# A change to a kernel

A Trainium2 kernel in raw Bass. Each change is traced through the code before it is run; then its result is given, and at the end why.

## The inputs

From the reference program:

~~~python
kernel_name = 'mk_recurrent_d4_jaxref_r8_984bf0'
~~~

The reference program's inputs, by name, type and shape:

~~~text
L0_attn_x: float32 [1, 2048, 128]
L0_attn_Wq: float32 [128, 128]
L0_attn_bq: float32 [128]
L0_attn_Wk: float32 [128, 128]
L0_attn_bk: float32 [128]
L0_attn_Wv: float32 [128, 128]
L0_attn_bv: float32 [128]
L0_attn_Wo: float32 [128, 128]
L0_attn_bo: float32 [128]
L0_ffn_weight: float32 [128, 128]
L0_ffn_aux_weight1: float32 [128, 128]
L0_ffn_aux_weight2: float32 [128, 128]
L0_ffn_bias: float32 [128]
L1_attn_Wq: float32 [128, 128]
L1_attn_bq: float32 [128]
L1_attn_Wk: float32 [128, 128]
L1_attn_bk: float32 [128]
L1_attn_Wv: float32 [128, 128]
L1_attn_bv: float32 [128]
L1_ffn_router_weight: float32 [32, 128]
L1_ffn_e_score_bias: float32 [32]
L1_ffn_gate_up_proj: float32 [32, 128, 128]
L1_ffn_down_proj: float32 [32, 128, 64]
L1_ffn_shared_gate_w: float32 [128, 128]
L1_ffn_shared_up_w: float32 [128, 128]
L1_ffn_shared_down_w: float32 [128, 128]
L2_attn_W_qkv: float32 [384, 128]
L2_attn_b_qkv: float32 [384]
L2_ffn_Wg: float32 [128, 24]
L2_ffn_W1: float32 [24, 128, 512]
L2_ffn_b1: float32 [24, 512]
L2_ffn_W2: float32 [24, 512, 128]
L2_ffn_b2: float32 [24, 128]
L2_ffn_ln_hid_w: float32 [4, 512]
L2_ffn_ln_hid_b: float32 [4, 512]
L2_ffn_ln_out_w: float32 [128]
L2_ffn_ln_out_b: float32 [128]
L3_attn_qw: float32 [128, 128]
L3_attn_kw: float32 [128, 128]
L3_attn_vw: float32 [128, 128]
L3_attn_ow: float32 [128, 128]
L3_ffn_Wr: float32 [128, 8]
L3_ffn_br: float32 [8]
L3_ffn_W1: float32 [8, 128, 512]
L3_ffn_b1: float32 [8, 512]
L3_ffn_W2: float32 [8, 512, 128]
L3_ffn_b2: float32 [8, 128]
~~~

## The kernel

This version passes the check below. Parts that the changes do not touch are left out, as marked.

~~~python
from contextlib import ExitStack
import concourse.bass as bass
import numpy as np
from concourse import mybir
F32, BF16, I32 = mybir.dt.float32, mybir.dt.bfloat16, mybir.dt.int32
ALU, ACT, AX = mybir.AluOpType, mybir.ActivationFunctionType, mybir.AxisListType
T = 2048
D = 128
P = 128
NT = T // P
BLK = 512
NB = T // BLK
TPB = BLK // P
HEADS = 16
HD = D // HEADS
PARTS = 3
PRODUCTS = (3, 3, 1)
STK = sum(PRODUCTS) * HD
HALF = 64
# ... lines 20 to 28 left out
class Chain:
    def __init__(self, engine, sem):
        self.engine, self.sem, self.n = engine, sem, 0
# ... lines 32 to 35 left out
class Stage:
    def __init__(self, nc, tag):
        self.nc, self.tag, self.ctx, self.sems = nc, tag, ExitStack(), []
# ... lines 39 to 45 left out
    def sb(self, name, shape, dt=F32):
        return self.ctx.enter_context(self.nc.sbuf_tensor(f"{self.tag}_{name}", list(shape), dt))
    def ps(self, name, shape, dt=F32):
        return self.ctx.enter_context(self.nc.psum_tensor(f"{self.tag}_{name}", list(shape), dt))
    def sem(self, name):
        sem = self.nc.alloc_semaphore(f"{self.tag}_{name}")
        self.sems.append(sem)
        return sem
# ... lines 54 to 58 left out
    for _ in range(3):
# ... lines 60 to 86 left out
class Norm:
    def __init__(self, K, S, layer, pT):
        self.K, self.layer, self.pT = K, layer, pT
        self.mv = S.sb("norm_mv", [P, NT, 2])
        self.var, self.rstd, self.tmp = (S.sb(f"norm_{n}", [P, NT]) for n in ("var", "rstd", "tmp"))
        self.order, self.normed, self.turned, self.kept = (
            S.sem(f"norm_{n}") for n in ("order", "normed", "turned", "kept"))
# ... lines 94 to 97 left out
    def dve(self, dve):
        K, mv = self.K, self.mv
        chain = Chain(dve, self.order)
        if self.layer == 0:
            for t in range(NT):
                last = dve.bn_stats(K.stats[:, t, :], K.x[:, t, :])
            chain(last)
        for t in range(NT):
            last = dve.bn_aggr(mv[:, t, :], K.stats[:, t, :])
# ... lines 107 to 126 left out
class Top1Routing:
    def __init__(self, nc, K, S, logits_bank, places_bank):
        E, SH = L3_E, [P, NT, L3_E]
        self.K = K
        self.raw, self.shifted, self.gates, self.hit, self.cand, self.chosen, self.base, self.count, self.through = (
            S.sb(n, SH) for n in ("raw", "shifted", "gates", "hit", "cand", "chosen", "base", "count", "through"))
        self.ones_of = S.sb("ones_of", SH, BF16)
        self.none, self.total, self.idx, self.slot = (S.sb(n, [P, NT]) for n in ("none", "total", "idx", "slot"))
        self.fills, self.tiles_of, self.end, self.start = (
            S.sb("fills", [P, E, NT]), S.sb("tiles_of", [P, E]), S.sb("end", [P, E]), S.sb("start", [P, E]))
        self.behind, self.expert = S.sb("behind", [P, L3_TILES, E]), S.sb("expert", [P, L3_TILES])
        self.routed, self.exp_ready, self.exped, self.order, self.picked, self.located, self.counted = (
            S.sem(f"route_{n}") for n in ("routed", "exp_ready", "exped", "order", "picked", "located", "counted"))
        self.logits_bank, self.places_bank = logits_bank, places_bank
        self.logits = logits_bank[:, 0:NT * E].rearrange("p (t e) -> p t e", e=E)
        self.within, self.counts = (places_bank[:, n * NT * E:(n + 1) * NT * E].rearrange("p (t e) -> p t e", e=E)
                                    for n in range(2))
# ... lines 144 to 158 left out
    def dve_step(self, dve, i):
        K, E, SH = self.K, L3_E, [P, NT, L3_E]
# ... lines 161 to 188 left out
        if i == 3:
            dve.wait_ge(self.located, 1)
            chain(dve.tensor_copy(self.count[:, :, :], self.counts))
            for e in range(E):
                last = dve.tensor_tensor_scan(self.through[:, :, e], self.count[:, :, e], self.none[:, :], 0.0,
# ... lines 194 to 220 left out
def head_projections(nc, K, layer, wq, wk, wv=None, bq=None, bk=None, rope=None, first=(), loads=()):
    with Stage(nc, f"proj{layer}") as S:
# ... lines 223 to 301 left out
        def _(act):
# ... lines 303 to 311 left out
            for n in range(N + 1):
# ... lines 313 to 321 left out
                if n >= 1:
                    w, b = divmod(n - 1, NB)
                    act.wait_ge(r1, n)
                    part, left = parts[w][1][:, b * BLK:(b + 1) * BLK], rest[:, (n - 1) % 4, :]
# ... lines 326 to 336 left out
        def _(dve):
# ... lines 338 to 344 left out
            def turn(n):
                w, b = divmod(n, NB)
                cols = slice(b * BLK, (b + 1) * BLK)
                dve.wait_ge(projected, n + 1)
                chain(dve.tensor_tensor(swp[:, n % 2, :], ps_swap[:, n % 2, :], rope[3][:, cols], ALU.mult))
                if n >= 4:
                    dve.wait_ge(hi, n - 3)
                chain(dve.tensor_tensor(full[:, n % 4, :], pq[:, n % 4, :], rope[2][:, cols], ALU.mult))
                dve.tensor_tensor(full[:, n % 4, :], full[:, n % 4, :], swp[:, n % 2, :], ALU.add).then_inc(whole, 1)
            if rope:
                turn(0)
            for n in range(N + 1):
                if rope and n + 1 < N:
                    turn(n + 1)
                if n < N:
# ... lines 360 to 363 left out
                    part = parts[w][0][:, b * BLK:(b + 1) * BLK]
                    if rope:
                        dve.tensor_tensor(rest[:, n % 4, :], full[:, n % 4, :], part, ALU.subtract).then_inc(r1, 1)
                    else:
                        dve.scalar_tensor_tensor(rest[:, n % 4, :], pq[:, n % 4, :], (scale, 1.0)[w], part, ALU.mult,
                                                 ALU.subtract).then_inc(r1, 1)
                if n >= 1:
# ... lines 371 to 373 left out
                    if rope:
                        dve.tensor_tensor(parts[w][2][:, cols], rest[:, (n - 1) % 4, :], parts[w][1][:, cols],
                                          ALU.subtract).then_inc(lo, 1)
                    else:
                        dve.scalar_tensor_tensor(parts[w][2][:, cols], rest[:, (n - 1) % 4, :], (bias[:, :], bk)[w],
                                                 parts[w][1][:, cols], ALU.add, ALU.subtract).then_inc(lo, 1)
# ... lines 380 to 386 left out
def key_loads(K, h):
    for part, n in enumerate(PRODUCTS):
        at = sum(PRODUCTS[:part]) * HD
        yield at, at + n * HD, K.parts[1][h, part].unsqueeze(0).broadcast_to([n, HD, T])
def first_queries(K):
    for half in (0, HALF):
        for row, end, src in query_loads(K, 0):
            yield K.first_q[half + row:half + end, :], src
def first_keys(K, half):
    for row, end, src in key_loads(K, 0):
        yield K.first_k[half + row:half + end, :], src
def causal_plan(causal):
    def piece(u, b, second=False):
        return u, b, max(b * BLK, u * P if causal else 0), (b + 1) * BLK, second
    runs = []
    if causal:
        units = [[piece(u, b) for b in range(NB)] for u in range(4)]
# ... lines 404 to 410 stand in the diff
        each = 1 if causal else 2
        for k in range(0, len(blocks), each):
            runs.append((i, blocks[k:k + each], causal and k + each >= len(blocks)))
    return units, runs
def attention_heads(nc, K, layer, causal, scatter=None, spread=()):
    units, runs = causal_plan(causal)
    NU, ITEMS = len(units), len(runs)
    chunks = [(u, k) + piece for u, pieces in enumerate(units) for k, piece in enumerate(pieces)]
    NC = len(chunks)
    first_chunk = [NB * u for u in range(NU + 2)]
    ROUND = 3
    SLACK = 2
# ... lines 423 to 429 stand in the diff
                for u in range(NU)]
# ... lines 431 to 441 stand in the diff
        vh = [S.sb(f"vh{i}", [P, NT, SHIFT + VW]) for i in range(ROUND)]
# ... lines 443 to 450 stand in the diff
        max_parts = S.sb("max_parts", [P, P // NT, NT], BF16)
        max_rows = S.sb("max_rows", [PARTS * NT, P], BF16)
        pS = S.ps("pS", [P, RING, BLK])
        pM = S.ps("pM", [P, FILLED, BLK])
        pO = S.ps("pO", [P, BLK])
        preset, scored, exped, filled, taken, splitting, split, rows_in, v_in, used, ot_kept, zeroed = (
            S.sem(n) for n in ("preset", "scored", "exped", "filled", "taken", "splitting", "split", "rows_in", "v_in",
# ... lines 458 to 464 stand in the diff
        last_stored, others_stored = S.sem("last_stored"), S.sem("others_stored")
# ... lines 466 to 479 stand in the diff
                for row, end, src in query_loads(K, h):
                    yield qs[c % ROUND][half + row:half + end, :], src, stacked[c % ROUND]
                for row, end, src in key_loads(K, h):
                    yield ks[c % ROUND][half + row:half + end, :], src, stacked[c % ROUND]
        def split_max(queue, g):
# ... lines 485 to 498 stand in the diff
            for k, b in SECOND:
                queue.dma_start(K.head_more[h, :, (b - 2) * BLK:(b - 1) * BLK], ot[c][k * 32 + SHIFT:k * 32 + SHIFT + HD + 1, :])\
                     .then_inc(stored, 16)
        LAST = HEADS - 1
        def store_last(queue, turn):
            queue.wait_ge(ot_kept, LAST + 2)
            kept = ot[LAST % ROUND]
            pieces = [(K.head_out[LAST, :, b * BLK:(b + 1) * BLK], kept[b * 32:b * 32 + HD + 1, :]) for b in range(NB)]
            pieces += [(K.head_more[LAST, :, (b - 2) * BLK:(b - 1) * BLK], kept[k * 32 + SHIFT:k * 32 + SHIFT + HD + 1, :])
                       for k, b in SECOND]
            for dst, src in pieces[turn::2]:
# ... lines 510 to 519 stand in the diff
                        sp.wait_ge(scored, EVENTS * (ROUND * p + c) + 2 + 2 * i)
                        sp.dma_start(dst, src).then_inc(sem, 16)
                if causal and ROUND * p + c > 0:
# ... lines 523 to 531 stand in the diff
                    sp.dma_start(dst, src).then_inc(sem, 16)
            sp.wait_ge(K.first_stored[causal][1], 16 * PARTS)
            for dst, src in first_keys(K, 0):
                sp.dma_start(dst, src).then_inc(K.first_loaded[causal], 16)
            for w in range(2):
                for a in range(PARTS):
                    sp.dma_start(K.parts[w][1:, a, :, :], K.parts_made[w][a][HD:, :]).then_inc(others_stored, 16)
            sp.wait_ge(others_stored, 16 * 2 * PARTS)
            sp.wait_ge(ones_set[1], 1)
# ... lines 541 to 547 stand in the diff
                sp.wait_ge(ot_stored[c], 16 * STORES * len(range(c, LAST, ROUND)))
            if causal:
                store_last(sp, 0)
# ... lines 551 to 557 stand in the diff
            def take_v(p, c):
                h = ROUND * p + c
                if not isinstance(h, int) or h >= ROUND:
                    pool.wait_ge(ot_stored[c % ROUND], 16 * STORES * (p + c // ROUND))
                pool.tensor_copy(vh[c % ROUND][:, :, SHIFT:SHIFT + HD], K.v[:, :, bass.ds(h * HD, HD)]).then_inc(v_in, 1)
            def one_head(p, c):
                h = ROUND * p + c
# ... lines 565 to 575 stand in the diff
                u, k, _, b, c0, _, _ = chunks[n]
                at = k * BLK + c0 - b * BLK
                pool.wait_ge(exped, EVENTS * (ROUND * p + c) + place(p, c, n) + 2)
                pool.affine_select(probs[u % 2][:, at:at + P], probs[u % 2][:, at:at + P], [[1, P]], ALU.is_ge, 0.0, base=0,
                                   channel_multiplier=-1)\
                    .then_inc(masked, 1)
            def causal_head(p, c):
                h = ROUND * p + c
                for u in range(NU):
                    for n in diagonal[u]:
                        mask(p, c, n)
                    if u == 0 and exists(p, c + 1):
                        pool.wait_ge(used, NU * h + 2)
# ... lines 589 to 597 left out
            pool.wait_ge(K.first_stored[causal][1], 16 * PARTS)
            for dst, src in first_keys(K, HALF):
                pool.dma_start(dst, src).then_inc(K.first_by_pool[causal], 16)
            for i in range(1, ROUND):
                pool.memset(ks[i][HALF // 2:HALF, :], 1.0).then_inc(ones_set[i], 1)
# ... lines 603 to 606 left out
            for i in range(ROUND):
                pool.memset(vh[i][:, :, SHIFT + HD:SHIFT + HD + 1], 1.0).then_inc(v_preset, 1)
# ... lines 609 to 618 left out
        def _(pe):
            def bank_of(c, j, k):
                return (BLOCKS * c + before[j] + k) % FILLED
            def fill(p, c, j):
                n = BLOCKS * (ROUND * p + c) + before[j + 1]
                i, blocks, _ = runs[j]
                if j == 0:
                    loads = LOADS * (p + c // ROUND + 1) + (FIRST_LOADS - LOADS if c % ROUND == 0 else 0)
                    pe.wait_ge(stacked[c % ROUND], 16 * loads)
                    if (p, c) == (0, 0):
                        pe.wait_ge(K.first_by_pool[causal], 16 * FIRST_BY_POOL)
                if not isinstance(n, int) or n > FILLED:
                    pe.wait_ge(taken, n - FILLED)
                for k, (b, w) in enumerate(blocks):
                    rows = slice(HALF, HALF + STK)
# ... lines 634 to 644 stand in the diff
                h = ROUND * p + c
# ... lines 646 to 653 stand in the diff
                pe.matmul(pS[:, slot, 0:c1 - c0], ks[c % ROUND][rows, u * P:(u + 1) * P], qs[c % ROUND][rows, c0:c1],
                          start=True, stop=True).then_inc(scored, 1)
            def sum_unit(p, c, u):
                h = ROUND * p + c
                if u == 0:
                    pe.wait_ge(v_in, h + 1)
                    pe.wait_ge(ot_kept, h + 1)
                pe.wait_ge(exped, EVENTS * h + place(p, c, first_chunk[u + 1] - 1) + 2)
                if causal:
                    pe.wait_ge(masked, DIAGONAL * h + sum(len(those) for those in diagonal[:u + 1]))
                for k, (t, b, c0, c1, second) in enumerate(units[u]):
                    group = [n for n, ch in enumerate(chunks) if ch[1] == k]
                    at = 0 if second else SHIFT
# ... lines 667 to 671 left out
            def one_head(p, c):
                for u in range(NU):
                    sum_unit(p, c, u)
                    new = [(c + n // NC, n % NC) for n in range(first_chunk[u + 1] + RING, first_chunk[u + 2] + RING)]
                    new = [(d, n) for d, n in new if exists(p, d)]
                    todo = [(c + d, j) for d, j in ahead(u) if exists(p, c + d)]
                    if causal:
                        behind = [-(-(i + 1) * len(new) // (len(todo) + 1)) for i in range(len(todo))]
                    else:
                        behind = [1 + 2 * i for i in range(len(todo))]
                    for k in range(len(new) + 1):
                        for (d, j), at in zip(todo, behind):
                            if at == k:
# ... lines 685 to 711 stand in the diff
                e, slot = event
                act.wait_ge(scored, e + 1)
                act.activation(max_rows[:, :], pS[:, slot, :].bitcast(BF16)[0:PARTS * NT, 0:P], ACT.Copy)\
                   .then_inc(exped, 1)
            def keep_sums(h):
                act.wait_ge(used, NU * (h + 1) + 2)
                act.activation(ot[h % ROUND][:, :], pO[:, :], ACT.Copy).then_inc(ot_kept, 1)
            def one_head(p, c):
                h = ROUND * p + c
# ... lines 721 to 728 stand in the diff
                        act.wait_ge(used, NU * h + u + 1)
                    act.activation(probs[u % 2][:, k * BLK + c0 - b * BLK:(k + 1) * BLK], pS[:, slot, 0:c1 - c0], ACT.Exp)\
                       .then_inc(exped, 1)
            if feed:
                feed.act_all(act)
            if causal:
                act.activation(mask_end[:, BLK - P:BLK], K.neg_above[:, :], ACT.Copy).then_inc(masked_set, 1)
            act.activation(warm[:, :], K.x[:, 0, 0:1], ACT.Exp)
            keep_rows((0, 0))
# ... lines 738 to 743 stand in the diff
        @block.vector
        def _(dve):
            def take(p, c, j):
                g, n = ROUND * p + c, ITEMS * (ROUND * p + c) + j
                i, blocks, masked = runs[j]
                dve.wait_ge(filled, n + 1)
                at = [(BLOCKS * c + before[j] + k) % FILLED for k in range(len(blocks))]
                if not causal:
                    both = pM[:, at[0]:at[0] + 2, :]
                    dve.reduce_max(run_max[:, i, blocks[0][0] // 2:blocks[0][0] // 2 + 1], both.rearrange("p k c -> p (k c)"),
                                   AX.X).then_inc(taken, 2)
                else:
                    for (b, w), bank in zip(blocks, at):
                        if masked:
                            if BLOCKS * g + before[j] > TPB:
                                dve.wait_ge(taken, BLOCKS * g + before[j] - TPB + 1)
                            dve.tensor_tensor_reduce(masked_out[:, i % TPB, 0:w], pM[:, bank, 0:w], mask_end[:, BLK - w:BLK], 1.0,
# ... lines 761 to 780 stand in the diff
                        dve.tensor_copy(ot[c][:, :], pO[:, :]).then_inc(ot_kept, 1)
# ... lines 782 to 802 stand in the diff
    def __init__(self, K, S, ring, probs):
        self.K, self.ring, self.probs = K, ring, probs
        self.ffn, self.ffn_kept, self.tanhed, self.gate_kept, self.bias_gated = (
            S.sem(n) for n in ("ffn", "ffn_kept", "tanhed", "gate_kept", "bias_gated"))
    def pe_step(self, pe, m):
        K, ring = self.K, self.ring.shape[1]
        n, b = divmod(m, NB)
# ... lines 810 to 826 left out
    def act_all(self, act):
        K, ring = self.K, self.ring.shape[1]
        for m in range(self.STEPS):
# ... lines 830 to 832 left out
            if n < 2:
                act.activation(self.probs[n][:, cols], self.ring[:, m % ring, :], ACT.Copy).then_inc(self.ffn_kept, 1)
# ... lines 835 to 846 left out
    def pool_gate_bias(self, pool):
        K = self.K
        pool.wait_ge(self.gate_kept, NB)
        pool.tensor_tensor(K.xn[:, :, :], K.g[:, :, :], K.row["L0_attn_bo"].unsqueeze(1).broadcast_to([P, NT, D]), ALU.mult)\
            .then_inc(self.bias_gated, 1)
        pool.wait_ge(self.bias_gated, 1)
        pool.tensor_tensor(K.x[:, :, :], K.x[:, :, :], K.xn[:, :, :], ALU.add).then_inc(self.bias_gated, 1)
# ... lines 854 to 882 stand in the diff
        queue.wait_ge(self.last_inverted, 1)
        for b in range(turn, NB, 2):
            row = b * 32 + HD
            queue.dma_start(K.inv0[rows, b * BLK:(b + 1) * BLK],
                            self.inv_last[row:row + 1, :].unsqueeze(1).broadcast_to([1, HD, BLK]))\
# ... lines 888 to 897 stand in the diff
        pR = S.ps("pR", [P, NB, BLK])
        scaled, rows, order = (S.sem(n) for n in ("scaled", "rows", "order"))
        block = S.block()
        tiles = [slice(c * TPB, (c + 1) * TPB) for c in range(NB)]
        @block.tensor
# ... lines 903 to 911 left out
        def _(dve):
            chain = Chain(dve, order)
            for c in range(NB):
                cols = slice(c * BLK, (c + 1) * BLK)
                dve.wait_ge(K.last_in[c], 32)
                dve.tensor_tensor(sums[:, cols], sums[:, cols], inv[:, cols], ALU.mult).then_inc(scaled, 1)
# ... lines 918 to 927 left out
class Top6Routing:
    def __init__(self, nc, K, A, S):
        E = L1_E
        self.K, self.A = K, A
        self.shifted, self.gates, self.score, self.mask, self.hit = (
            S.sb(n, [P, NT, E]) for n in ("shifted", "gates", "score", "mask", "hit"))
        self.mx, self.total = S.sb("mx", [P, NT]), S.sb("total", [P, NT])
        self.top, self.place = S.sb("top", [P, NT, 8]), S.sb("place", [P, NT, 8])
        self.place_u = S.sb("place_u", [P, NT, 8], mybir.dt.uint32)
        self.combT = S.sb("combT", [E, T])
        (self.routed, self.exp_ready, self.exped, self.order, self.weighed, self.turned, self.comb_kept) = (
            S.sem(f"route_{n}") for n in (
                "routed", "exp_ready", "exped", "order", "weighed", "turned", "comb_kept"))
# ... lines 941 to 964 left out
    def dve_step(self, dve, i, bank):
        K, E = self.K, L1_E
# ... lines 967 to 984 left out
        if i == 2:
            for t in range(NT):
                last = dve.max(self.top[:, t, :], self.score[:, t, :])
            chain(last)
        if i == 3:
            for t in range(NT):
                last = dve.max_index(self.place_u[:, t, :], self.top[:, t, :], self.score[:, t, :])
# ... lines 992 to 1007 left out
def attention_row_sums(nc, K, A, layer, wq, wk, wv, bq, bk, bv, loads=()):
    scale = float(np.float32(1.0) / np.sqrt(np.float32(D)))
    with Stage(nc, f"rowsum{layer}") as S:
# ... lines 1011 to 1014 left out
        pS = [S.ps(f"pS{n}", [P, T]) for n in range(2)]
        norm = Norm(K, S, layer, pS[1][:, T // 2:].rearrange("p (n c) -> p n c", c=BLK))
        (projected, kept, vproj, vkept, scored, maxed, exped, order) = (
            S.sem(n) for n in ("projected", "kept", "vproj", "vkept", "scored", "maxed", "exped", "order"))
# ... lines 1019 to 1246 left out
class Attention2:
    def __init__(self, K, S, banks):
        self.K = K
        self.w_qk, self.b_qk = (K.w["L2_Wq"], K.w["L2_Wk"]), (K.col["L2_bq"], K.col["L2_bk"])
        self.wv, self.bv = K.w["L2_Wv"], K.row["L2_bv"]
        self.scale = float(np.float32(1.0) / np.sqrt(np.float32(D)))
        self.qT, self.kT = S.sb("qT", [P, T]), S.sb("kT", [P, T])
        self.row_max, self.neg, self.den, self.inv = (S.sb(n, [P, NT]) for n in ("row_max", "neg", "den", "inv"))
        self.probs = [S.sb(f"probs{n}", [P, T]) for n in range(2)]
        self.probsT = S.sb("probsT", [P, 2, NT, P])
        self.pS, self.pT, self.pO = banks[:, 0:NB, :], banks[:, NB, :], banks[:, NB + 1, 0:D]
        self.pV = banks[:, NB:NB + 2, :]
        self.scores_row = self.pS.rearrange("p b c -> p (b c)")
        (self.projected, self.kept, self.vproj, self.vkept, self.scored, self.maxed, self.exped, self.turned,
         self.turn_kept, self.summed, self.inverted, self.finished, self.order) = (
            S.sem(n) for n in ("projected", "kept", "vproj", "vkept", "scored", "maxed", "exped", "turned",
                               "turn_kept", "summed", "inverted", "finished", "att_order"))
        self.groups = [i // TPB + 1 for i in ATT_ORDER]
        self.before = [sum(self.groups[:s]) for s in range(NT + 1)]
# ... lines 1266 to 1291 left out
    def pe_step(self, pe, s):
        K = self.K
        def turn(c):
            i, n = ATT_ORDER[s - 1], self.before[s - 1] + c
            if c == 0:
                pe.wait_ge(self.exped, s)
            if n >= 1:
                pe.wait_ge(self.turn_kept, n)
            for j in range(TPB * c, min(i + 1, TPB * (c + 1))):
                mm = pe.transpose(self.pT[:, j % TPB * P:(j % TPB + 1) * P],
                                  self.probs[(s - 1) % 2][:, j * P:(j + 1) * P], K.ident[:, :])
            mm.then_inc(self.turned, 1)
        def sums(c):
# ... lines 1305 to 1372 left out
def layer2(nc, K, A):
    E, H, R, SH = L2_E, L2_H, L2_HALF, [P, NT, L2_E]
    GT = NT // L2_GROUPS
    HALF_TILES = NT // 2
    with Stage(nc, "second") as S:
# ... lines 1378 to 1382 left out
        def part(n):
# ... lines 1384 to 1402 left out
        bias, bias_more, sel = S.sb("bias", [R, H + D], BF16), S.sb("bias_more", [R, H + D], BF16), S.sb(
# ... lines 1404 to 1434 left out
        X_AT = [0, 1, 2, 3, 4, 5, 6, 7, 4, 5, 6, 7]
# ... lines 1436 to 1594 left out
        def _(act):
# ... lines 1596 to 1627 left out
            def keep_y(n):
                j, at = divmod(n, L2_AT_ONCE)
# ... lines 1630 to 1861 left out
class Top1Scatter:
    def __init__(self, nc, K):
        self.K, self.scattered = K, nc.alloc_semaphore("scattered3")
        self.listed = nc.alloc_semaphore("listed3")
# ... lines 1866 to 1868 left out
        K = self.K
# ... lines 1870 to 1874 left out
        K = self.K
# ... lines 1876 to 1887 left out
        K = self.K
# ... lines 1889 to 1893 left out
def experts_top1(nc, K, out):
    RING, rows, rows_in = L3_RING, K.rows3, K.rows3_in
    with Stage(nc, "experts3") as S:
# ... lines 1897 to 1900 left out
        sums, den, packed = S.sb("sums", [P, T]), S.sb("den", [P, T]), S.sb("packed", [P, HEADS * T // P])
# ... lines 1902 to 1906 left out
        sums_in, den_in, inverted, inv_stored, inv_in, scaled, projected, s_kept, order = (
            S.sem(n) for n in ("sums_in", "den_in", "inverted", "inv_stored", "inv_in", "scaled", "projected", "s_kept",
                               "order"))
# ... lines 1910 to 1915 left out
        pS = [pT[:, 0, :], pT[:, 1, :], pA[:, 0, :], pA[:, 1, :]]
        LAST = L3_TILES - 1
# ... lines 1918 to 1956 left out
        def _(pe):
            def turn(k):
                pe.wait_ge(rows_in[k // RING], 16 * len(range(k // RING * RING, min((k // RING + 1) * RING, L3_TILES))))
                if k >= 2:
                    pe.wait_ge(turn_kept, k - 1)
                pe.transpose(pT[:, k % 2, 0:P], rows[:, k, :], K.ident[:, :]).then_inc(turned, 1)
# ... lines 1963 to 2005 left out
        def _(act):
# ... lines 2007 to 2011 left out
            def rectify(k):
# ... lines 2013 to 2016 left out
                for f in range(2):
                    last = act.activation(innerT[:, n, f * P:(f + 1) * P], pA[:, n, f * P:(f + 1) * P], ACT.Relu,
# ... lines 2019 to 2033 left out
            for c in range(NB):
                act.wait_ge(got_in[c], 16)
                for t in range(c * TPB, (c + 1) * TPB):
                    last = act.activation(gate[:, t, :], got[:, t, :], ACT.Silu, scale=K.gate[:, t:t + 1])
                last.then_inc(gated, 1)
        @block.vector
        def _(dve):
# ... lines 2041 to 2048 left out
            def rectify(k):
# ... lines 2050 to 2055 left out
                for f in (2, 3):
                    last = dve.tensor_scalar(innerT[:, n, f * P:(f + 1) * P], pB[:, n, (f - 2) * P:(f - 1) * P],
# ... lines 2058 to 2099 left out
def recurrent_layers(nc, A, out):
    with ExitStack() as ctx:
        def sb(name, shape, dt=F32):
            return ctx.enter_context(nc.sbuf_tensor(f"k_{name}", list(shape), dt))
        def dram(name, shape, dt=F32):
            return nc.dram_tensor(f"k_{name}_dram", tuple(shape), dt, kind="Internal").ap()
        K = Kept()
        K.x, K.xn, K.s, K.g, K.v = (sb(n, [P, NT, D]) for n in ("x", "xn", "s", "g", "v"))
        K.xnT = sb("xnT", [D, T])
        K.ident = sb("ident", [P, P])
        K.ident_b, K.above_b, K.ones_b, K.neg_above, K.neg_below = (
            sb(n, [P, P], BF16) for n in ("ident_b", "above_b", "ones_b", "neg_above", "neg_below"))
        K.squares = sb("squares", [D, len(SQUARES), D])
        K.w = {n: K.squares[:, i, :] for i, n in enumerate(SQUARES)}
        K.narrow = sb("narrow", [P, sum(NARROW.values())])
        K.col, at = {}, 0
# ... lines 2116 to 2118 left out
        K.iota, K.floor, K.after = K.col["c_iota"], K.col["c_floor"], K.col["c_after"]
        K.wr1, K.wg2, K.wr3 = K.col["wr1"], K.col["wg2"], K.col["wr3"]
        K.sgate1, K.sup1, K.sdown1 = K.w["sgate1"], K.w["sup1"], K.w["sdown1"]
        K.rows_of = sb("rows_of", [P, sum(ROWS.values())])
        K.row, at = {}, 0
        for n, width in ROWS.items():
            K.row[n] = K.rows_of[:, at:at + width]
            at += width
        K.stats = sb("stats", [P, NT, 6])
        K.coef = sb("coef", [P, 2, NT])
# ... lines 2129 to 2134 stand in the diff
                                  for slots, w in ((slots_x, D), (slots_hid, L2_H)))
        K.h_slots, K.y_slots = ([dram(f"{n}{k}", (L2_SLOTS, w)) for k in range(2)]
                                for n, w in (("h_slots", L2_H), ("y_slots", D)))
        slots_x3 = dram("x3_slots", (L3_TILES * P * D,))
        K.x3_slots, K.y_tokens = slots_x3.rearrange("(n d) -> n d", d=D), dram("y_tokens", (T + L3_TILES * P, D))
        K.token_of, K.token_ids = dram("token_of", (L3_TILES * P, 1), I32), sb("token_ids", [P, NT], I32)
        K.rows3_in = [nc.alloc_semaphore(f"rows3_in{n}") for n in range(L3_GROUPS)]
        K.slot_token = sb("slot_token", [P, L3_TILES], I32)
        K.head_more = dram("head_more", (HEADS, HD + 1, T // 2))
        K.head_inv = dram("head_inv", (HEADS, T))
        K.last_in = [nc.alloc_semaphore(f"last_in{b}") for b in range(NB)]
        K.sums0, K.inv0 = K.xnT, K.s[:, :, :].rearrange("p t d -> p (t d)")
        K.to_clear = [a[0:n * w].rearrange("(p c) -> p c", p=P) for a, n, w in (
            *((a, L2_SLOTS, D) for a in slots_x), *((a, L2_SLOTS, L2_H) for a in slots_hid),
            (slots_x3, L3_TILES * P, D))]
        K.slot3_i, K.gate = sb("slot3_i", [P, NT], I32), sb("gate", [P, NT])
        K.tile_expert = sb("tile_expert", [P, L3_TILES], I32)
        K.weights_loaded, K.l1_loaded, K.rope_loaded, K.l3_loaded, K.cleared = (
            nc.alloc_semaphore(n) for n in ("weights_loaded", "l1_loaded", "rope_loaded", "l3_loaded", "cleared"))
        K.clears = 16 * (2 + sum(-(-a.shape[1] // CLEAR) for a in K.to_clear))
        with ExitStack() as layer1:
# ... lines 2156 to 2158 left out
            K.comb1, K.comb_stored = dram("comb1", (L1_E, T)), nc.alloc_semaphore("comb_stored")
# ... lines 2160 to 2183 left out
        K.w1_3, K.w2_3 = sb("w1_3", [D, L3_E, L3_H + L3_F]), sb("w2_3", [P, L3_E, L3_F, D])
        K.b2_3, K.rows3 = sb("b2_3", [P, L3_E, D]), sb("rows3", [P, L3_TILES, D])
# ... lines 2186 to 2215 left out
def layouts(I):
    A = {n: a for n, a in I.items() if n[:3] in ("L0_", "L1_", "L3_") or n.startswith("L2_ffn")}
# ... lines 2218 to 2245 left out
def kernel(**inputs):
# ... lines 2247 to 2251 left out
    for name, a in laid_out.items():
        a = np.ascontiguousarray(a)
        arrays[f"in_{name}_dram"] = a
        A[name] = nc.dram_tensor(f"in_{name}_dram", a.shape, mybir.dt.from_np(a.dtype), kind="ExternalInput").ap()
# ... lines 2256 to 2259 left out
~~~

## The check

Each version is built for the chip and then run in the instruction-level simulator with its race detector on. The run must end, and the outputs must be finite and agree with the reference within bounds. A version can fail by a data race, a semaphore race, a deadlock, NaN or inf, wrong values, a read of memory that it has not written, or a refusal by the build. The simulator fills memory that was never written with NaN and refuses most reads of bytes that still belong to an earlier tile.

## Change 1, to the kernel above

~~~diff
--- before.py
+++ after.py
@@ -404,7 +404,7 @@
         units += [[piece(u + 8, 3, True)] + [piece(u, b) for b in (1, 2, 3)] for u in range(4, 8)]
         units += [[piece(u, 3, True), piece(u, 2, True), piece(u + 1, 2), piece(u + 1, 3)] for u in (8, 10)]
     else:
-        units = [[piece(u, b) for b in range(NB)] for u in range(NT)]
+        units = [[piece(u + k // 2, 2 * half + k % 2, half == 1) for k in range(4)] for half in range(2) for u in range(0, NT, 2)]
     for i in range(NT):
         hi = (i + 1) * P if causal else T
         blocks = [(b, min(BLK, hi - b * BLK)) for b in range(NB) if b * BLK < hi]
@@ -423,7 +423,10 @@
     LEAD = SLACK + (ITEMS * 2 // 5 if causal else ITEMS // 4)
     EVEN = 550
     FILLED, RING = (3, 4) if causal else (4, 3)
-    SHIFT = 16 if causal else 0
+    SHIFT = 16
+    TURNED = ITEMS if causal else ITEMS // 2
+    TURNS_A_HEAD = ITEMS // TURNED
+    TILES = NT // TURNS_A_HEAD
     before = [sum(len(blocks) for _, blocks, _ in runs[:j]) for j in range(ITEMS + 1)]
     BLOCKS = before[-1]
     diagonal = [[n for n in range(first_chunk[u], first_chunk[u + 1]) if causal and chunks[n][4] == chunks[n][2] * P]
@@ -431,11 +434,16 @@
     DIAGONAL = sum(len(those) for those in diagonal)
     load = [EVEN + sum(c1 - c0 for _, _, c0, c1, _ in pieces) for pieces in units]
     upto = [round(ITEMS * sum(load[:u]) / sum(load)) for u in range(NU + 1)]
-    TURN_UNIT = min(u for u in range(NU) if upto[u] + LEAD >= ITEMS + SLACK)
-    TURN_AT = first_chunk[TURN_UNIT + 1] + RING
-    EVENTS = NC + 1
+    IN_FRONT = TURNED + LEAD
+    def turn_at(item):
+        unit = min(u for u in range(NU) if upto[u] + IN_FRONT >= item + SLACK)
+        return first_chunk[unit + 1] + RING
+    TURNS = [(turn_at(d * ITEMS + (part + 1) * TURNED), d, part)
+             for d, part in ([(1, 0)] if causal else [(0, 1), (1, 0)])]
+    TURN_AT = TURNS[-1][0]
+    EVENTS = NC + len(TURNS)
     def ahead(u):
-        return [(1, j) if j < ITEMS else (2, j - ITEMS) for j in range(upto[u] + LEAD, upto[u + 1] + LEAD)]
+        return [divmod(j, ITEMS) for j in range(upto[u] + IN_FRONT, upto[u + 1] + IN_FRONT)]
     with Stage(nc, f"heads{layer}") as S:
         qs = [K.first_q] + [S.sb(f"qs{i}", [P, T], BF16) for i in range(1, ROUND)]
         ks = [K.first_k] + [S.sb(f"ks{i}", [P, T], BF16) for i in range(1, ROUND)]
@@ -443,8 +451,8 @@
         ot = [S.sb(f"ot{i}", [P, BLK]) for i in range(ROUND)]
         probs = [S.sb(f"probs{i}", [P, T]) for i in range(2)]
         run_max = S.sb("run_max", [P, NT, NB])
-        neg_max = S.sb("neg_max", [P, NT])
-        left, warm = S.sb("left", [P, NT]), S.sb("warm", [P, 1])
+        neg_max = S.sb("neg_max", [P, TILES])
+        left, warm = S.sb("left", [P, TILES]), S.sb("warm", [P, 1])
         if causal:
             mask_end, masked_out = S.sb("mask_end", [P, BLK], BF16), S.sb("masked_out", [P, TPB, BLK], BF16)
         masked = S.sem("masked")
@@ -458,7 +466,7 @@
                                "used", "ot_kept", "zeroed"))
         v_preset, masked_set = S.sem("v_preset"), S.sem("masked_set")
         feed = None if causal else FirstFeedForward(K, S, pS, probs)
-        divide = None if causal else Denominators(K, S, ot[(HEADS - 1) % ROUND][:, :])
+        divide = None if causal else Denominators(K, S, SHIFT)
         ones_set = [None] + [S.sem(f"ones_set{i}") for i in range(1, ROUND)]
         stacked = [K.first_loaded[causal]] + [S.sem(f"stacked{i}") for i in range(1, ROUND)]
         ot_stored = [S.sem(f"ot_stored{i}") for i in range(ROUND)]
@@ -466,14 +474,19 @@
         block = S.block()
         LOADS, FIRST_LOADS, FIRST_BY_POOL = 10, len(PRODUCTS), 4 + len(PRODUCTS)
         SECOND = sorted({(k, b) for _, k, _, b, _, _, second in chunks if second})
-        STORES = NB + len(SECOND)
+        SUMS = sorted({(k, b, second) for _, k, _, b, _, _, second in chunks})
+        STORES = NB + len(SECOND) if causal else len(SUMS)
         def every_head(one_head):
             for h in range(HEADS):
                 one_head(h // ROUND, h % ROUND)
         def exists(p, c):
             return not isinstance(p, int) or ROUND * p + c < HEADS
         def place(p, c, n):
-            return n + (1 if n >= TURN_AT and exists(p, c + 1) else 0)
+            return n + sum(1 for at, d, _ in TURNS if n >= at and exists(p, c + d))
+        def turn_event(p, c, i):
+            return EVENTS * (ROUND * p + c) + TURNS[i][0] + i + 1
+        def turning(p, c, n):
+            return [(i, d, part) for i, (at, d, part) in enumerate(TURNS) if n == at and exists(p, c + d)]
         def load_stacks(p, c):
             h = ROUND * p + c
             for half in (0, HALF):
@@ -485,14 +498,20 @@
             queue.wait_ge(splitting, 4 * g + 1)
             if g > 0:
                 queue.wait_ge(rows_in, 16 * PARTS * g)
-            queue.tensor_copy(max_parts[:, 0, :], neg_max[:, :]).then_inc(splitting, 1)
+            queue.tensor_copy(max_parts[:, 0, 0:TILES], neg_max[:, :]).then_inc(splitting, 1)
             queue.wait_ge(splitting, 4 * g + 2)
-            queue.tensor_tensor(left[:, :], neg_max[:, :], max_parts[:, 0, :], ALU.subtract).then_inc(splitting, 1)
+            queue.tensor_tensor(left[:, :], neg_max[:, :], max_parts[:, 0, 0:TILES], ALU.subtract).then_inc(splitting, 1)
             queue.wait_ge(splitting, 4 * g + 3)
-            queue.tensor_copy(max_parts[:, 1, :], left[:, :]).then_inc(splitting, 1)
+            queue.tensor_copy(max_parts[:, 1, 0:TILES], left[:, :]).then_inc(splitting, 1)
             queue.wait_ge(splitting, 4 * g + 4)
-            queue.tensor_tensor(max_parts[:, 2, :], left[:, :], max_parts[:, 1, :], ALU.subtract).then_inc(split, 1)
+            queue.tensor_tensor(max_parts[:, 2, 0:TILES], left[:, :], max_parts[:, 1, 0:TILES], ALU.subtract).then_inc(split, 1)
         def store_sums(queue, h, c, stored):
+            if not causal:
+                for k, b, second in SUMS:
+                    at = k * 32 + (SHIFT if second else 0)
+                    queue.dma_start((K.head_out, K.head_two)[k // 2][h, :, b * BLK:(b + 1) * BLK], ot[c][at:at + HD + 1, :])\
+                         .then_inc(stored, 16)
+                return
             for b in range(NB):
                 queue.dma_start(K.head_out[h, :, b * BLK:(b + 1) * BLK], ot[c][b * 32:b * 32 + HD + 1, :])\
                      .then_inc(stored, 16)
@@ -510,10 +529,11 @@
                 queue.dma_start(dst, src).then_inc(last_stored, 16)
         @block.sync
         def _(sp):
-            def load_max_rows(c):
+            def load_max_rows(c, part):
+                at = part * TILES * P
                 for a in range(PARTS):
-                    sp.dma_start(qs[c % ROUND][STK + a:STK + a + 1, :].rearrange("o (t c) -> o t c", c=P),
-                                 max_rows[a * NT:(a + 1) * NT, :]).then_inc(rows_in, 16)
+                    sp.dma_start(qs[c % ROUND][STK + a:STK + a + 1, at:at + TILES * P].rearrange("o (t c) -> o t c", c=P),
+                                 max_rows[a * NT:a * NT + TILES, :]).then_inc(rows_in, 16)
             def one_head(p, c):
                 if exists(p, c + 2):
                     for i, (dst, src, sem) in enumerate(load_stacks(p, c + 2)):
@@ -523,9 +543,10 @@
                     h = ROUND * p + c - 1
                     sp.wait_ge(ot_kept, h + 2)
                     store_sums(sp, h, h % ROUND, ot_stored[h % ROUND])
-                if exists(p, c + 1):
-                    sp.wait_ge(exped, EVENTS * (ROUND * p + c) + TURN_AT + 2)
-                    load_max_rows(c + 1)
+                for i, (_, d, part) in enumerate(TURNS):
+                    if exists(p, c + d):
+                        sp.wait_ge(exped, turn_event(p, c, i) + 1)
+                        load_max_rows(c + d, part)
                 if scatter:
                     scatter.load_rows(sp, ROUND * p + c)
                 for dst, src, sem in spread[ROUND * p + c:ROUND * p + c + 1]:
@@ -541,7 +562,7 @@
             for dst, src, sem in load_stacks(0, 1):
                 sp.dma_start(dst, src).then_inc(sem, 16)
             sp.wait_ge(exped, 1)
-            load_max_rows(0)
+            load_max_rows(0, 0)
             sp.wait_ge(ones_set[2], 1)
             every_head(one_head)
             for c in range(ROUND):
@@ -551,7 +572,7 @@
                 sp.wait_ge(last_stored, 16 * STORES)
             else:
                 divide.sp_others(sp)
-                sp.wait_ge(ot_kept, LAST + 2)
+                sp.wait_ge(divide.merged_kept, 1)
                 divide.sp_last(sp)
         @block.gpsimd
         def _(pool):
@@ -565,11 +586,11 @@
                 if exists(p, c + 1):
                     pool.wait_ge(used, NU * h + 2)
                     take_v(p, c + 1)
-                if exists(p, c + 1):
-                    split_max(pool, h + 1)
+                split_max(pool, 2 * h + 1)
                 if feed and h == 1:
                     feed.pool_gate_bias(pool)
                 if exists(p, c + 1):
+                    split_max(pool, 2 * h + 2)
                     pool.wait_ge(ot_kept, h + 2)
                     store_sums(pool, h, c, ot_stored[c])
             def mask(p, c, n):
@@ -634,11 +655,11 @@
                     mm = pe.matmul(pM[:, bank_of(c, j, k), 0:w], qs[c % ROUND][rows, i * P:(i + 1) * P],
                                    ks[c % ROUND][rows, b * BLK:b * BLK + w], start=True, stop=True)
                 mm.then_inc(filled, 1)
-            def turn(p, c, event):
+            def turn(g, event):
                 e, slot = event
                 if not isinstance(e, int) or e >= RING:
                     pe.wait_ge(exped, e - RING + 1)
-                pe.wait_ge(split, ROUND * p + c + 1)
+                pe.wait_ge(split, g + 1)
                 pe.transpose(pS[:, slot, :].bitcast(BF16)[:, 0:P], max_parts[:, :, :].rearrange("p a t -> p (a t)"),
                              K.ident_b[:, :]).then_inc(scored, 1)
             def score_chunk(p, c, n):
@@ -646,8 +667,8 @@
                 _, _, u, _, c0, c1, _ = chunks[n]
                 e = EVENTS * h + place(p, c, n) + 1
                 slot = (EVENTS * (ROUND * p + c) + place(p, c, n) + 1) % RING
-                if n == 0:
-                    pe.wait_ge(rows_in, 16 * PARTS * (h + 1))
+                if n % (NC // TURNS_A_HEAD) == 0:
+                    pe.wait_ge(rows_in, 16 * PARTS * (TURNS_A_HEAD * h + n // (NC // TURNS_A_HEAD) + 1))
                 if not isinstance(e, int) or e >= RING:
                     pe.wait_ge(exped, e - RING + 1)
                 rows = slice(0, STK + PARTS)
@@ -685,27 +706,32 @@
                                 fill(p, d, j)
                         if k < len(new):
                             d, n = new[k]
-                            if d == c and n == TURN_AT and exists(p, c + 1):
-                                turn(p, c + 1, (EVENTS * (ROUND * p + c) + TURN_AT + 1, (EVENTS * (ROUND * p + c) + TURN_AT + 1) % RING))
+                            for i, t, part in turning(p, c, n) if d == c else ():
+                                turn(TURNS_A_HEAD * (ROUND * p + c + t) + part, (turn_event(p, c, i), turn_event(p, c, i) % RING))
                             score_chunk(p, d, n)
-            AT_ONCE = 6
+            AT_ONCE = 7
             for m in range(AT_ONCE if feed else 0):
                 feed.pe_step(pe, m)
             pe.wait_ge(preset, 1)
-            for j in range(ITEMS):
+            for j in range(TURNED):
                 fill(0, 0, j)
                 if feed and j % 2 == 1 and AT_ONCE + j // 2 < feed.STEPS:
                     feed.pe_step(pe, AT_ONCE + j // 2)
             if feed:
                 feed.pe_done(pe)
-            for j in range(SLACK):
-                fill(0, 1, j)
-            turn(0, 0, (0, 0))
-            for j in range(SLACK, LEAD):
-                fill(0, 1, j)
+            for j in range(TURNED, TURNED + SLACK):
+                fill(0, *divmod(j, ITEMS))
+            turn(0, (0, 0))
+            for j in range(TURNED + SLACK, IN_FRONT):
+                fill(0, *divmod(j, ITEMS))
             for n in range(first_chunk[1] + RING):
                 score_chunk(0, 0, n)
             every_head(one_head)
+            if divide:
+                pe.wait_ge(divide.sel_made, 6)
+                pe.wait_ge(ot_kept, LAST + 2)
+                pe.wait_ge(exped, EVENTS * HEADS - 1)
+                pe.matmul(pS[:, 0, :], divide.sel[:, :], ot[LAST % ROUND][:, :], start=True, stop=True).then_inc(divide.merged, 1)
         @block.scalar
         def _(act):
             def keep_rows(event):
@@ -721,8 +747,8 @@
                 for n, (u, k, _, b, c0, c1, _) in enumerate(chunks):
                     if not causal and n == RING and h > 0:
                         keep_sums(h - 1)
-                    if n == TURN_AT and exists(p, c + 1):
-                        keep_rows((EVENTS * h + TURN_AT + 1, (EVENTS * (ROUND * p + c) + TURN_AT + 1) % RING))
+                    for i, _, _ in turning(p, c, n):
+                        keep_rows((turn_event(p, c, i), turn_event(p, c, i) % RING))
                     slot = (EVENTS * (ROUND * p + c) + place(p, c, n) + 1) % RING
                     act.wait_ge(scored, EVENTS * h + place(p, c, n) + 2)
                     if k == 0:
@@ -738,6 +764,8 @@
             every_head(one_head)
             if not causal:
                 keep_sums(HEADS - 1)
+                act.wait_ge(divide.merged, 1)
+                act.activation(divide.last[:, :], pS[:, 0, :], ACT.Copy).then_inc(divide.merged_kept, 1)
                 divide.spread_inverse(act, 1)
             else:
                 store_last(act, 1)
@@ -761,20 +789,21 @@
                                                      LOWEST, ALU.add, ALU.max, run_max[:, i, b:b + 1]).then_inc(taken, 1)
                             continue
                         dve.reduce_max(run_max[:, i, b:b + 1], pM[:, bank, 0:w], AX.X).then_inc(taken, 1)
-                if j < ITEMS - 1:
+                if j % TURNED < TURNED - 1:
                     return
-                dve.wait_ge(taken, BLOCKS * (g + 1))
-                if g > 0:
-                    dve.wait_ge(split, g)
-                dve.tensor_reduce(neg_max[:, :], run_max[:, :, :], AX.X, ALU.max, negate=True).then_inc(splitting, 1)
+                part = j // TURNED
+                m = TURNS_A_HEAD * g + part
+                dve.wait_ge(taken, BLOCKS * g + before[j + 1])
+                if m > 0:
+                    dve.wait_ge(split, m)
+                dve.tensor_reduce(neg_max[:, :], run_max[:, part * TILES:(part + 1) * TILES, :], AX.X, ALU.max, negate=True)\
+                   .then_inc(splitting, 1)
                 if causal:
-                    split_max(dve, g)
+                    split_max(dve, m)
                 else:
-                    dve.wait_ge(splitting, 4 * g + 1)
+                    dve.wait_ge(splitting, 4 * m + 1)
             def one_head(p, c):
                 h = ROUND * p + c
-                if divide and h == LAST:
-                    divide.dve_others(dve)
                 for u in range(NU):
                     if causal and u == NU - 1:
                         dve.wait_ge(used, NU * (h + 1) + 2)
@@ -782,21 +811,23 @@
                     for d, j in ahead(u):
                         if exists(p, c + d):
                             take(p, c + d, j)
+                if divide and h == LAST:
+                    divide.dve_others(dve)
             if causal:
                 dve.memset(mask_end[:, 0:BLK - P], 0.0).then_inc(masked_set, 1)
-            dve.memset(max_parts[:, PARTS:, :], 0.0)
+            dve.memset(max_parts[:, :, :] if TILES < NT else max_parts[:, PARTS:, :], 0.0)
             dve.memset(run_max[:, :, :], LOWEST).then_inc(preset, 1)
             if causal:
                 dve.wait_ge(masked_set, 2)
             dve.engine_nop().then_inc(used, 2)
             dve.engine_nop().then_inc(ot_kept, 1)
-            for j in range(ITEMS):
-                take(0, 0, j)
-            for j in range(LEAD):
-                take(0, 1, j)
+            if divide:
+                divide.dve_select(dve)
+            for j in range(IN_FRONT):
+                take(0, *divmod(j, ITEMS))
             every_head(one_head)
             if divide:
-                dve.wait_ge(ot_kept, LAST + 2)
+                dve.wait_ge(divide.merged_kept, 1)
                 divide.dve_last(dve)
 class FirstFeedForward:
     STEPS = 4 * NB
@@ -854,29 +885,45 @@
     def pe_done(self, pe):
         pe.wait_ge(self.ffn_kept, self.STEPS)
 class Denominators:
-    def __init__(self, K, S, last):
-        self.K, self.last = K, last
+    def __init__(self, K, S, shift):
+        self.K, self.shift = K, shift
         self.others = HEADS - 1
-        self.packed = S.sb("packed", [P, HEADS * T // P])
+        self.packed, self.packed_two = (S.sb(n, [P, HEADS * T // P]) for n in ("packed", "packed_two"))
+        self.sums_two = K.xn[:, :, :].rearrange("p t d -> p (t d)")
+        self.sel, self.last = S.sb("sel", [P, P]), S.sb("merged_sums", [P, BLK])
         self.inv_last = S.sb("inv_last", [P, BLK])
-        self.den_in, self.inverted, self.inv_stored, self.rows_in, self.last_inverted = (
-            S.sem(f"divide_{n}") for n in ("den_in", "inverted", "inv_stored", "rows_in", "last_inverted"))
+        (self.den_in, self.added, self.inverted, self.inv_stored, self.sums_in, self.rows_in, self.last_inverted, self.sel_made,
+         self.merged, self.merged_kept) = (S.sem(f"divide_{n}") for n in (
+             "den_in", "added", "inverted", "inv_stored", "sums_in", "rows_in", "last_inverted", "sel_made", "merged",
+             "merged_kept"))
+    def dve_select(self, dve):
+        ident = self.K.ident
+        dve.memset(self.sel[:, :], 0.0).then_inc(self.sel_made, 1)
+        dve.wait_ge(self.sel_made, 1)
+        for b in range(NB):
+            at = b % 2 * 32 + b // 2 * self.shift
+            dve.tensor_tensor(self.sel[:, b * 32:b * 32 + self.shift], ident[:, at:at + self.shift],
+                              ident[:, at + HALF:at + HALF + self.shift], ALU.add).then_inc(self.sel_made, 1)
+        dve.wait_ge(self.sel_made, 1 + NB)
+        dve.engine_nop().then_inc(self.sel_made, 1)
     def sp_others(self, sp):
         K, n, rows = self.K, self.others, slice(0, self.others * HD)
-        sp.dma_start(self.packed[rows, :], K.head_out[0:n, HD, :].rearrange("h (c t) -> h c t", c=HD))\
-          .then_inc(self.den_in, 16)
-        sp.dma_start(K.sums0[rows, :], K.head_out[0:n, 0:HD, :]).then_inc(self.rows_in, 16)
+        for packed, src in ((self.packed, K.head_out), (self.packed_two, K.head_two)):
+            sp.dma_start(packed[rows, :], src[0:n, HD, :].rearrange("h (c t) -> h c t", c=HD)).then_inc(self.den_in, 16)
+        for sums, src in ((K.sums0, K.head_out), (self.sums_two, K.head_two)):
+            sp.dma_start(sums[rows, :], src[0:n, 0:HD, :]).then_inc(self.sums_in, 16)
         sp.wait_ge(self.inverted, 1)
         sp.dma_start(K.head_inv[0:n].rearrange("h (c t) -> (h c) t", c=HD), self.packed[rows, :])\
           .then_inc(self.inv_stored, 16)
         sp.wait_ge(self.inv_stored, 16)
         sp.dma_start(K.inv0[rows, :], K.head_inv[0:n].unsqueeze(1).broadcast_to([n, HD, T])).then_inc(self.rows_in, 16)
+        sp.wait_ge(self.added, 2)
     def sp_last(self, sp):
         K, rows = self.K, slice(self.others * HD, P)
         for b in range(NB):
             sp.dma_start(K.sums0[rows, b * BLK:(b + 1) * BLK], self.last[b * 32:b * 32 + HD, :])\
               .then_inc(K.last_in[b], 16)
-        sp.wait_ge(self.rows_in, 32)
+        sp.wait_ge(self.rows_in, 16)
         self.spread_inverse(sp, 0)
     def spread_inverse(self, queue, turn):
         K, rows = self.K, slice(self.others * HD, P)
@@ -888,10 +935,14 @@
                  .then_inc(K.last_in[b], 16)
     def dve_others(self, dve):
         rows = slice(0, self.others * HD)
-        dve.wait_ge(self.den_in, 16)
+        dve.wait_ge(self.den_in, 32)
+        dve.tensor_tensor(self.packed[rows, :], self.packed[rows, :], self.packed_two[rows, :], ALU.add).then_inc(self.added, 1)
+        dve.wait_ge(self.added, 1)
         dve.reciprocal(self.packed[rows, :], self.packed[rows, :]).then_inc(self.inverted, 1)
+        dve.wait_ge(self.sums_in, 32)
+        dve.tensor_tensor(self.K.sums0[rows, :], self.K.sums0[rows, :], self.sums_two[rows, :], ALU.add).then_inc(self.added, 1)
     def dve_last(self, dve):
-        dve.reciprocal(self.inv_last[:, :], self.last).then_inc(self.last_inverted, 1)
+        dve.reciprocal(self.inv_last[:, :], self.last[:, :]).then_inc(self.last_inverted, 1)
 def finish_layer0(nc, K):
     with Stage(nc, "finish0") as S:
         sums, inv = K.sums0, K.inv0
@@ -2129,6 +2180,7 @@
         K.slot_i, K.place_i = sb("slot_i", [P, 2, NT], I32), sb("place_i", [P, 2, NT], I32)
         K.parts = [dram(f"parts{w}", (HEADS, PARTS, HD, T), BF16) for w in range(2)]
         K.head_out = dram("head_out", (HEADS, HD + 1, T))
+        K.head_two = dram("head_two", (HEADS, HD + 1, T))
         slots_x, slots_hid = ([dram(f"{n}{k}", ((L2_SLOTS + T) * w,)) for k in range(2)]
                               for n, w in (("x_slots", D), ("hid_slots", L2_H)))
         K.x_slots, K.hid_slots = ([a.rearrange("(n d) -> n d", d=w) for a in slots]
~~~

### Trace

1. Hunks, in order.
 - `causal_plan`: the non-causal units become pairs of tiles by half of the query columns.
 - Constants: `SHIFT = 16` for both cases; new `TURNED`, `TURNS_A_HEAD`, `TILES`, `IN_FRONT`, `TURNS`, `EVENTS`, `ahead`.
 - `neg_max`, `left`: [P, TILES]. `Denominators` takes `SHIFT`.
 - `STORES`, `SUMS`, `place`, `turn_event`, `turning`: counts of events and stores.
 - `split_max`, `store_sums`: slices of `max_parts`; second DRAM target `head_two`.
 - SP: `load_max_rows` by part, the loop over `TURNS`, the wait on `merged_kept`.
 - Pool: two `split_max` calls a head.
 - PE: `turn(g, event)`, `rows_in` counts, the prologue (`AT_ONCE = 7`, `range(TURNED)`), a merge matmul into `pS[:, 0, :]`.
 - ACT: `keep_rows` by turn, copy of the merged sums.
 - DVE: `take` by part, `dve_others` moved, `max_parts` memset, `dve_select`.
 - `Denominators`: `packed_two`, `sums_two` over `K.xn`, `sel`, `last`, new semaphores. DRAM `head_two`.

2. Constants, non-causal. With `each` = 2 and four blocks a tile, ITEMS = 16 * 2 = 32, so TURNED = 16, TURNS_A_HEAD = 2, TILES = 8, LEAD = 2 + 8 = 10, IN_FRONT = 26. There are 16 units of four chunks, NC = 64, and `upto[u]` = 2u. `turn_at(32)` needs 2u + 26 >= 34, u = 4, giving 20 + 3 = 23. `turn_at(48)` gives u = 12, 52 + 3 = 55. TURNS = [(23, 0, 1), (55, 1, 0)] and EVENTS = 66. Causal: TURNED = ITEMS = 40 and one turn a head, as before.

3. Do events number without gap? Head h: chunk 22 is 66h+23, turn 0 is 66h+24, chunk 23 is 66h+25; chunk 54 is 66h+56, turn 1 is 66h+57, chunk 55 is 66h+58, chunk 63 is 66h+66; the next head's chunk 0 is 66h+67. In head 15 the second turn is absent, so its last chunk is 66*15+65 = 1055. ACT's `EVENTS * h + place(p, c, n) + 2` is the event plus one. The numbering holds.

4. Are the rows of maxima loaded before use? Items 0..15 cover tiles 0..7, which are query columns 0..1023, blocks 0 and 1; chunks 0..31 use only those. Chunk 0 waits `16 * PARTS * (2h + 1)`, chunk 32 waits for 2h + 2. Load order is initial, then (h, part 1), (h+1, part 0), so the counts match. `max_rows[a * NT:a * NT + TILES, :]` picks the eight transposed rows of part a, since `max_parts` keeps a stride of 16 and the memset covers all of it when TILES < NT.

5. Can `neg_max`, `max_parts` or `max_rows` be overwritten early? DVE waits `split` >= m before `neg_max`; `split_max` waits `rows_in` >= 48 * g before `max_parts`; `max_rows` is rewritten only after that split and the transpose. `splitting` gains four per turn, one by DVE and three by pool, matching `4 * g + 1`. This ordering closes the steady state.

6. Does PE's first part supply everything its partners wait for? Quote: `AT_ONCE = 7`, `for m in range(AT_ONCE if feed else 0): feed.pe_step(pe, m)`. With `feed` set this issues steps 0..6. Next `for j in range(TURNED)` with `if feed and j % 2 == 1 and AT_ONCE + j // 2 < feed.STEPS: feed.pe_step(pe, AT_ONCE + j // 2)`. TURNED is 16. Trips: j = 1 gives step 7, j = 3 gives 8, j = 9 gives 11, j = 13 gives 13, j = 15 gives 7 + 7 = 14. The loop ends at j = 15. `STEPS = 4 * NB` = 16, so steps 0..15 are needed and step 15 is never issued.

7. Was this covered before? The old loop ran `range(ITEMS)` = 32 with `AT_ONCE = 6`: j = 19 gave step 15 and the bound cut off the rest. The shorter loop needs eight steps at once to reach 15; seven leave one short.

8. Who waits for step 15? `act_all` runs `for m in range(self.STEPS)`, and its printed kept branch for n < 2 reads `self.ring[:, m % ring, :]` and raises `ffn_kept` by 1. `pe_done` is `pe.wait_ge(self.ffn_kept, self.STEPS)`, that is 16. For m = 15 (n = 3, b = 3) ACT has no matmul result to take; its own wait is in lines left out. Could another `pe_step` call come later? The remaining PE code after `feed.pe_done(pe)` holds fills, the turn, score chunks, `every_head` and the merge; none calls `pe_step`. Even if one did, it would lie behind `pe_done`.

9. Could `ffn_kept` reach 16 without step 15? Each printed step is one (n, b) pair by `divmod(m, NB)`, and the passing version needed steps 0..15 for the same `STEPS`. If ACT did not wait for the sixteenth result, it would read an old ring bank; the lines that settle this are left out, but `ffn` in `pe_step` and the per-step `ffn_kept` point to a count of one each. Then ACT stays at m = 15 and PE at `pe_done` with `ffn_kept` = 15. ACT's `feed.act_all(act)` precedes the first `keep_rows((0, 0))`, and PE cannot issue fill 16, so DVE stalls on `filled`, SP on `exped` >= 1, and pool on later work. Nothing releases them.

10. Remaining places. The merge: `sel` for b = 0, 1, 2, 3 takes identity columns at 0, 32, 16, 48 and each plus 64, matching `SUMS`, where k and k + 2 share a block. Its wait `EVENTS * HEADS - 1` = 1055 covers event 1053, the last in slot 0 (1053 = 3 * 351). `sel_made` reaches 1 + 4 + 1 = 6. `K.xn` as `sums_two` is filled by SP after the stores' waits, long after pool's gate product in head 1. `store_sums` makes 8 DMAs and STORES = 8.

11. Space: `vh` grows by 16 * 16 elements a buffer, and `packed_two`, `sel` and `merged_sums` by 1024, 512 and 2048 bytes; the total cannot be formed from the printed lines, and this growth is small.

12. Weighing: the new event, turn and merge arithmetic closes everywhere it was tried. The one defect is the missing feed-forward step 15, met on every schedule in the prologue before the first score. The forecast is that PE and ACT wait for ever and the run stops as a deadlock.

Verdict before the run: it deadlocks (chance of passing: 4 in 100).

### Result

The version deadlocked.

~~~text
DeadlockException: Deadlock detected!
simulate(): machine quiescent with 22 timeline(s) still parked — deadlock:
  core 0 I-1456: parked on SemWait { wait: SyncWait { sync_type: semaphore, id: 140, ant_name: Some("heads0_ffn_kept"), wait_mode: sem_ge_imm, wait_value: Some(16), wait_reg: None }, receive_overhead_ns: 12 }
  core 0 I-385: parked on SemWait { wait: SyncWait { sync_type: semaphore, id: 127, ant_name: Some("heads0_exped"), wait_mode: sem_ge_imm, wait_value: Some(1), wait_reg: None }, receive_overhead_ns: 0 }
  core 0 I-6481: parked on SemWait { wait: SyncWait { sync_type: semaphore, id: 139, ant_name: Some("heads0_ffn"), wait_mode: sem_ge_imm, wait_value: Some(16), wait_reg: None }, receive_overhead_ns: 8 }
[cut]
~~~

## Trying a fix

Steps 6 to 9 found this. The cut message shows PE's `pe_done` parked on `heads0_ffn_kept` at 16, `heads0_ffn` awaited at 16, likely by ACT's feed, and SP on `heads0_exped` at 1. Eight loop steps need eight before them, so `AT_ONCE` is the place.

~~~diff
--- before.py
+++ after.py
@@ -710,5 +710,5 @@
                                 turn(TURNS_A_HEAD * (ROUND * p + c + t) + part, (turn_event(p, c, i), turn_event(p, c, i) % RING))
                             score_chunk(p, d, n)
-            AT_ONCE = 7
+            AT_ONCE = 8
             for m in range(AT_ONCE if feed else 0):
                 feed.pe_step(pe, m)
~~~

Steps 0 to 7 now precede the loop, and odd j from 1 to 15 gives steps 8 to 15, so both counts can reach 16. The order of steps is unchanged and no memory is added. Risks remain in what the deadlock hid: the total of SBUF was accepted by the build, but the zeroing of `vh` below `SHIFT` and the left-out waits of `pe_step` cannot be read. The printed turn and merge counts close, so a pass is likely. Chance of passing: 88 in 100.

The patched version passed the check.

The run confirms that one more step before the loop cures the fault; the patched version was not run on a chip. No printed order is added and nothing of the change is given up. The wait on `heads0_ffn` was given to ACT's feed from left-out lines, and marked likely. The zeroing of `vh`, also left out, proved no obstacle in this check. Another place to mend is after the loop: issuing the remaining step just before `feed.pe_done(pe)` should do as well, though that was not run.

## Why change 1 failed

The rule, that every awaited increment must be issued, comes from the code; no order of execution supplies a missing one. Before the change the 32 trips left room to spare, and the test `< feed.STEPS` cuts off only an excess. The Trainium skill's page on debugging hangs lists an unsatisfiable set of semaphore waits as a cause, so a chip would hang too (not run).

The trace in hindsight. The forecast was right. Steps 6 and 7 decided it, and both recount correctly.

Step 8 left ACT's own wait open, and step 9 rested on the left-out lines of `pe_step` and `act_all`. The message all but settles that doubt: a wait on `heads0_ffn` for the full count is parked, so the sixteenth step is awaited. It also confirms the waits that step 9 gave to `pe_done` and SP. The space sum of step 11 stayed unformed, but the build reached the simulator and the patched version passed with the same tiles, so space was no fault.

To carry over. When a change shortens a loop that also issues another job's steps, recount the last step index issued from the new trip count and compare it with the count that the consumer and the closing wait expect.
